# Window-attention block: earlier third-slot operand loads, per-chunk second layer-norm statistics, reordered early ScalarE work, relocated hidden-bias matmuls, and an earlier start of the relative-bias matmuls

A Trainium2 kernel in raw Bass, reviewed for correctness before it was run.

## The reference

~~~python
import numpy as np
import jax
import jax.numpy as jnp
def _softmax(x, axis=-1):
    return jax.nn.softmax(x, axis=axis)
def _gelu(x):
    return jax.nn.gelu(x, approximate=True)
def _silu(x):
    return jax.nn.silu(x)
def _sigmoid(x):
    return jax.nn.sigmoid(x)
def _layernorm(x, axis=-1, eps=1e-05):
    m = jnp.mean(x, axis=axis, keepdims=True)
    v = jnp.var(x, axis=axis, keepdims=True)
    return (x - m) / jnp.sqrt(v + eps)
def _scatter_add(tgt, idx, src, axis=0):
    return tgt.at[idx].add(src)
def _segment_sum(src, seg, n):
    return jax.ops.segment_sum(src, seg, n)
kernel_name = 'mk_conv_seq_d1_conv_nhwc768_r4_406329'
def setup_inputs(seed: int=0):
    np.random.seed(seed)
    _w = jnp.asarray
    def _rec_inputs():
        import jax
        import jax.numpy as jnp
        _gk = jax.random.key(seed)
        x = -0.0002221 + 1 * jax.random.normal(jax.random.fold_in(_gk, 1), (8, 16, 16, 192), jnp.float32)
        return x
    x = _rec_inputs()
    def _L0_conv_setup():
        import jax, jax.numpy as jnp
        import numpy as np
        B, H, W, C = (8, 16, 16, 192)
        HEADS = 12
        KD = C // HEADS
        WS = 14
        MLP_DIM = 768
        EPS = 1e-06
        def layer_norm(x, g, b):
            mu = jnp.mean(x, axis=-1, keepdims=True)
            var = jnp.var(x, axis=-1, keepdims=True)
            return (x - mu) * jax.lax.rsqrt(var + EPS) * g + b
        key = jax.random.key(seed)
        ks = jax.random.split(key, 10)
        s = 0.02
        return {'x': jax.random.normal(ks[0], (B, H, W, C), jnp.float32), 'ln1_g': jnp.ones((C,), jnp.float32), 'ln1_b': jnp.zeros((C,), jnp.float32), 'qkv_w': jax.random.normal(ks[1], (C, 3 * C), jnp.float32) * s, 'qkv_b': jnp.zeros((3 * C,), jnp.float32), 'proj_w': jax.random.normal(ks[2], (C, C), jnp.float32) * s, 'proj_b': jnp.zeros((C,), jnp.float32), 'rel_h': jax.random.normal(ks[3], (2 * WS - 1, KD), jnp.float32) * s, 'rel_w': jax.random.normal(ks[4], (2 * WS - 1, KD), jnp.float32) * s, 'ln2_g': jnp.ones((C,), jnp.float32), 'ln2_b': jnp.zeros((C,), jnp.float32), 'mlp_w1': jax.random.normal(ks[5], (C, MLP_DIM), jnp.float32) * s, 'mlp_b1': jnp.zeros((MLP_DIM,), jnp.float32), 'mlp_w2': jax.random.normal(ks[6], (MLP_DIM, C), jnp.float32) * s, 'mlp_b2': jnp.zeros((C,), jnp.float32)}
    _L0_conv_all = _L0_conv_setup()
    _L0_conv_in = {k: v for k, v in _L0_conv_all.items() if k in ('ln1_g', 'ln1_b', 'qkv_w', 'qkv_b', 'proj_w', 'proj_b', 'rel_h', 'rel_w', 'ln2_g', 'ln2_b', 'mlp_w1', 'mlp_b1', 'mlp_w2', 'mlp_b2')}
    del _L0_conv_all
    return {'x': x, 'L0_conv_ln1_g': _L0_conv_in['ln1_g'], 'L0_conv_ln1_b': _L0_conv_in['ln1_b'], 'L0_conv_qkv_w': _L0_conv_in['qkv_w'], 'L0_conv_qkv_b': _L0_conv_in['qkv_b'], 'L0_conv_proj_w': _L0_conv_in['proj_w'], 'L0_conv_proj_b': _L0_conv_in['proj_b'], 'L0_conv_rel_h': _L0_conv_in['rel_h'], 'L0_conv_rel_w': _L0_conv_in['rel_w'], 'L0_conv_ln2_g': _L0_conv_in['ln2_g'], 'L0_conv_ln2_b': _L0_conv_in['ln2_b'], 'L0_conv_mlp_w1': _L0_conv_in['mlp_w1'], 'L0_conv_mlp_b1': _L0_conv_in['mlp_b1'], 'L0_conv_mlp_w2': _L0_conv_in['mlp_w2'], 'L0_conv_mlp_b2': _L0_conv_in['mlp_b2']}
def reference(x, L0_conv_ln1_g, L0_conv_ln1_b, L0_conv_qkv_w, L0_conv_qkv_b, L0_conv_proj_w, L0_conv_proj_b, L0_conv_rel_h, L0_conv_rel_w, L0_conv_ln2_g, L0_conv_ln2_b, L0_conv_mlp_w1, L0_conv_mlp_b1, L0_conv_mlp_w2, L0_conv_mlp_b2):
    import jax
    import jax.numpy as jnp
    def _L0_conv_ref(x, ln1_g, ln1_b, qkv_w, qkv_b, proj_w, proj_b, rel_h, rel_w, ln2_g, ln2_b, mlp_w1, mlp_b1, mlp_w2, mlp_b2):
        import jax, jax.numpy as jnp
        import numpy as np
        B, H, W, C = (8, 16, 16, 192)
        HEADS = 12
        KD = C // HEADS
        WS = 14
        MLP_DIM = 768
        EPS = 1e-06
        def layer_norm(x, g, b):
            mu = jnp.mean(x, axis=-1, keepdims=True)
            var = jnp.var(x, axis=-1, keepdims=True)
            return (x - mu) * jax.lax.rsqrt(var + EPS) * g + b
        shortcut = x
        h = layer_norm(x, ln1_g, ln1_b)
        pad_h = -H % WS
        pad_w = -W % WS
        hp = jnp.pad(h, ((0, 0), (0, pad_h), (0, pad_w), (0, 0)))
        Hp, Wp = (H + pad_h, W + pad_w)
        nh, nw = (Hp // WS, Wp // WS)
        win = hp.reshape(B, nh, WS, nw, WS, C).transpose(0, 1, 3, 2, 4, 5)
        win = win.reshape(B * nh * nw, WS, WS, C)
        Bw = B * nh * nw
        N = WS * WS
        qkv = win.reshape(Bw, N, C) @ qkv_w + qkv_b
        qkv = qkv.reshape(Bw, N, 3, HEADS, KD).transpose(2, 0, 3, 1, 4)
        qkv = qkv.reshape(3, Bw * HEADS, N, KD)
        q, k, v = (qkv[0], qkv[1], qkv[2])
        scale = KD ** (-0.5)
        attn = jnp.einsum('bnd,bmd->bnm', q * scale, k)
        coords = jnp.arange(WS)[:, None] - jnp.arange(WS)[None, :] + (WS - 1)
        Rh = rel_h[coords]
        Rw = rel_w[coords]
        rq = q.reshape(Bw * HEADS, WS, WS, KD)
        bias_h = jnp.einsum('bhwc,hkc->bhwk', rq, Rh)
        bias_w = jnp.einsum('bhwc,wkc->bhwk', rq, Rw)
        attn = attn.reshape(Bw * HEADS, WS, WS, WS, WS)
        attn = attn + bias_h[..., :, None] + bias_w[..., None, :]
        attn = jax.nn.softmax(attn.reshape(Bw * HEADS, N, N), axis=-1)
        o = attn @ v
        o = o.reshape(Bw, HEADS, WS, WS, KD).transpose(0, 2, 3, 1, 4)
        o = o.reshape(Bw, WS, WS, C) @ proj_w + proj_b
        o = o.reshape(B, nh, nw, WS, WS, C).transpose(0, 1, 3, 2, 4, 5)
        o = o.reshape(B, Hp, Wp, C)[:, :H, :W, :]
        x2 = shortcut + o
        h2 = layer_norm(x2, ln2_g, ln2_b)
        m = jax.nn.gelu(h2 @ mlp_w1 + mlp_b1, approximate=False) @ mlp_w2 + mlp_b2
        return x2 + m
    def _gn(v, G=32, eps=1e-05):
        B_, H_, W_, C_ = v.shape
        g = v.reshape(B_, H_, W_, G, C_ // G)
        m = jnp.mean(g, axis=(1, 2, 4), keepdims=True)
        s = jnp.var(g, axis=(1, 2, 4), keepdims=True)
        return ((g - m) / jnp.sqrt(s + eps)).reshape(v.shape)
    def _ln_c(v, eps=1e-06):
        m = jnp.mean(v, axis=-1, keepdims=True)
        s = jnp.var(v, axis=-1, keepdims=True)
        return (v - m) / jnp.sqrt(s + eps)
    def _ln_t(v, eps=1e-05):
        m = jnp.mean(v, axis=-1, keepdims=True)
        s = jnp.var(v, axis=-1, keepdims=True)
        return (v - m) / jnp.sqrt(s + eps)
    def _to_tokens(v):
        B_, H_, W_, C_ = v.shape
        return v.reshape(B_, H_ * W_, C_)
    def _from_tokens(t, like):
        return t.reshape(like.shape)
    x = _L0_conv_ref(x, L0_conv_ln1_g, L0_conv_ln1_b, L0_conv_qkv_w, L0_conv_qkv_b, L0_conv_proj_w, L0_conv_proj_b, L0_conv_rel_h, L0_conv_rel_w, L0_conv_ln2_g, L0_conv_ln2_b, L0_conv_mlp_w1, L0_conv_mlp_b1, L0_conv_mlp_w2, L0_conv_mlp_b2)
    return x
_drawn_inputs = setup_inputs
def setup_inputs(seed=0):
    import zlib
    import numpy as np
    out = dict(_drawn_inputs(seed))
    spreads = {'L0_conv_ln1_g': (1.0, 0.6),
     'L0_conv_ln1_b': (0.0, 0.8),
     'L0_conv_qkv_b': (0.0, 0.283),
     'L0_conv_proj_b': (0.0, 0.1),
     'L0_conv_ln2_g': (1.0, 0.6),
     'L0_conv_ln2_b': (0.0, 0.8),
     'L0_conv_mlp_b1': (0.0, 0.279),
     'L0_conv_mlp_b2': (0.0, 0.1)}
    factors = {'L0_conv_qkv_w': 6.735, 'L0_conv_rel_h': 8.0, 'L0_conv_rel_w': 8.0}
    for name, (base, spread) in spreads.items():
        noise = np.random.default_rng([zlib.crc32(name.encode()), seed]).standard_normal(out[name].shape)
        drawn = base * np.exp(spread * noise) if base else spread * noise
        out[name] = jnp.asarray(drawn.astype(out[name].dtype))
    for name, factor in factors.items():
        out[name] = (out[name] * factor).astype(out[name].dtype)
    return out
~~~

## The kernel before

This version passed the check below.

Parts that the change does not touch are left out, as marked.

~~~python
from contextlib import ExitStack
import concourse.bass as bass
from concourse import mybir
F32 = mybir.dt.float32
F32R = mybir.dt.float32r
ACT = mybir.ActivationFunctionType
ALU = mybir.AluOpType
AX = mybir.AxisListType
B, H, W, C = 8, 16, 16, 192
HEADS = 12
KD = C // HEADS
WS = 14
MLP = 768
EPS = 1e-6
NIMG = H * W
T = B * NIMG
P = 128
NT = T // P
CHUNK = 512
NCH = T // CHUNK
WIN = WS * WS
HALF = WIN // 2
SIDE = WS * (W - WS)
REST = NIMG - WIN
MAIN = B * WIN
PAIR = 2 * REST
NP = B // 2
PADS = T
KCOLS = T + WIN
R_BIAS = 3 * KD
R_MASK = R_BIAS + 4 * WS
R_MAX = R_MASK + 6
ROWS = R_MAX + 2
MASKED = -1.0e30
A8 = 8
VD = KD + 1
QUAD = 2 * WIN + PAIR
RING = 3
LEAD = 3
# ... lines 40 to 46 left out
def window_attention_block(nc, x, qkv_w, proj_w, mlp_w1, mlp_w2, vectors, rows, rel, kconst, qconst, selector, ident_in, out):
    x_tiles = x.rearrange("b h w c -> (b h w) c").rearrange("(t p) c -> p t c", p=P)
    out_tiles = out.rearrange("b h w c -> (b h w) c").rearrange("(t p) c -> p t c", p=P)
    with ExitStack() as ctx:
# ... lines 51 to 61 left out
        def sem(name):
            return ctx.enter_context(nc.semaphore(name))
        ps = ctx.enter_context(nc.psum_tensor("ps", [P, 8, 512], F32))
# ... lines 65 to 118 left out
        BQKV = 8
        BM1 = 11
        SCL = 17
        BV = 20
# ... lines 123 to 149 left out
        REST_MAX_BANK, MAIN_MAX_BANK = 0, 1
        VALUE_BANKS = (2, 3, 6, 7)
# ... lines 152 to 163 left out
        N_LATE, N_HIDDEN = 6 * 16, 5 * 16
        block = ctx.enter_context(nc.Block())
        @block.sync
        def _(sp):
# ... lines 168 to 170 left out
            sp.dma_start(ident[:], ident_in).then_inc(s["vec_in"], 16)
            sp.dma_start(vec[:], vectors).then_inc(s["vec_in"], 16)
            load_x(1)
            for wt, r0, r1 in ((wq0, 0, P), (wq1, P, C)):
# ... lines 175 to 180 left out
            for j in range(A8):
                sp.dma_start(relc[KD * j:KD * (j + 1)], rel).then_inc(s["rel_in"], 16)
            def lay_constants(slot):
                k, q = kop[slot].bitcast(F32), qop[slot].bitcast(F32)
                for dst, n, c0, w in ((0, B, 0, WIN), (MAIN, NP, WIN, PAIR), (PADS, 1, WIN + PAIR, WIN)):
# ... lines 186 to 188 left out
                for dst, c0, w in ((0, 0, 2 * WIN), (MAIN, 2 * WIN, PAIR)):
                    sp.dma_start(q[R_MASK:ROWS, dst:dst + NP * w].rearrange("p (i t) -> p i t", i=NP),
                                 kst[0:ROWS - R_MASK, c0:c0 + w].unsqueeze(1).to_broadcast([ROWS - R_MASK, NP, w])
                                 ).then_inc(const_in[slot], 16)
            def load_operands(h):
                (tq, rq), (tk, rk) = place(h)
                q, k, sl = qop[h % RING].bitcast(F32), kop[h % RING].bitcast(F32), op_in[h % RING]
# ... lines 196 to 208 left out
                if h == 0:
                    sp.wait_ge(s["bhi_ready"], 8)
                    sp.wait_ge(s["blo_ready"], 8)
                if h == A8:
                    sp.wait_ge(s["bhi_ready"], 16)
                    sp.wait_ge(s["blo_ready"], 16)
                if h < A8:
                    sp.dma_start(q[R_BIAS:R_MASK], bias8[h:h + A8 * (WS - 1) + 1:A8]).then_inc(sl, 16)
                else:
                    n = HEADS - A8
                    for a_ in range(2):
                        r0 = 64 * a_ + h - A8
                        for l in range(2):
                            sp.dma_start(q[R_BIAS + 2 * a_ + l:R_MASK:4], bias4[r0:r0 + n * (WS - 1) + 1:n, l]).then_inc(sl, 16)
            sp.wait_ge(s["kst_in"], 32)
            lay_constants(0)
            lay_constants(1)
            sp.dma_start(wpe0[:], proj_w[0:P]).then_inc(s["wpe_in"], 16)
            sp.dma_start(wpe1[:], proj_w[P:C]).then_inc(s["wpe_in"], 16)
            load_operands(0)
            load_operands(1)
            def load_main_shifts(h):
                sp.wait_ge(s["shift_ready"], 2 * h + 1)
                sp.dma_start(qop[h % RING].bitcast(F32)[R_MAX:ROWS, 0:MAIN], shift[:, h % 2]).then_inc(shift_in[h % 2], 16)
            def load_rest_shifts(h):
                sp.wait_ge(s["shift_ready"], 2 * h + 2)
                sp.dma_start(qop[h % RING].bitcast(F32)[R_MAX:ROWS, MAIN:T], shift_rest[:, h % 2]).then_inc(rest_shift_in[h % 2], 16)
            load_main_shifts(0)
            load_rest_shifts(0)
            sp.wait_ge(s["vshift_ready"], 1)
            sp.wait_ge(s["bhi_ready"], 16)
            sp.wait_ge(s["blo_ready"], 16)
            lay_constants(2)
            for h in range(HEADS):
                if h + 2 < HEADS:
                    load_operands(h + 2)
                if h:
                    load_rest_shifts(h)
                if h + 1 < HEADS:
                    load_main_shifts(h + 1)
                if h == HEADS - 3:
                    for n in range(HEADS - RING, HEADS):
                        sp.wait_ge(op_in[n % RING], operands_loaded(n))
                    for dst, src in ((sel_in[:], selector), (rb[:, 0], rows[0:1, :].to_broadcast([P, C])),
# ... lines 253 to 260 left out
                if h == HEADS - 2:
                    for dst, src in ((wp1[:], proj_w[P:C]), (w10[:], mlp_w1[0:P]), (w11[0:C - P], mlp_w1[P:C]),
                                     (w11[C - P:P], mlp_w1[P:C]), (w2t[:], mlp_w2.rearrange("(m p) c -> p m c", p=P))):
                        sp.dma_start(dst, src).then_inc(s["hidden_in"], 16)
            sp.wait_ge(s["osb_ready"], 2 * HEADS)
            for n, (dst, src) in enumerate(output_rows(HEADS - 1)):
                sp.dma_start(dst, src).then_inc(s["last_out_in"] if n else s["last_den_in"], 16)
            sp.wait_ge(s["rden_ready"], 3)
            for l in range(2):
                sp.dma_start(rd[4 * l:4 * (l + 1), 1].bitcast(F32), den_parts[:, 2, l]).then_inc(s["rd1_in"], 16)
            for t in range(0, NT, 2):
                sp.wait_ge(s["y_ready"], t // 2 + 1)
                sp.dma_start(out_tiles[:, t:t + 2], xn2[:, t:t + 2]).then_inc(s["y_out"], 16)
            sp.wait_ge(s["y_out"], 16 * (NT // 2))
        @block.gpsimd
        def _(pool):
            g = nc.gpsimd
            n_chain = [0]
            def after(ins):
                n_chain[0] += 1
                ins.then_inc(s["chain_pool"], 1)
                pool.wait_ge(s["chain_pool"], n_chain[0])
            def normalise(c):
                pool.wait_ge(x_in[c], 16)
                pool.wait_ge(s["rstd_ready"], c + 1)
                for k in range(4):
                    t = 4 * c + k
                    g.tensor_scalar(xt[:, 4 * c + k], xt[:, 4 * c + k], rstd[:, t:t + 1], nmr[:, t:t + 1],
                                    ALU.mult, ALU.add).then_inc(s["xn_ready"], 1)
            def split_lo(m, c):
                pool.wait_ge(s["hi_ready"], 3 * c + m + 1)
                n = slice(2 * c * WIN, 2 * (c + 1) * WIN)
                g.tensor_tensor(lo[m][:, n].rearrange("p (i h w) -> p i h w", i=2, h=WS).bitcast(F32R),
# ... lines 294 to 296 left out
            def relative_tables():
                pool.wait_ge(s["rel_in"], 16 * A8)
                for d, nh in ((reld8, A8), (reld4, HEADS - A8)):
                    g.tensor_tensor(d[:].rearrange("p a r j -> p (a r) j"),
# ... lines 301 to 306 left out
            for c in range(NCH):
                for m in range(3):
                    split_lo(m, c)
            pool.wait_ge(s["bs_ready"], 1)
            def pads(m, n):
                b_ = bs[:, m:m + 1].to_broadcast([P, WIN])
                g.tensor_copy(hi[m][:, PADS:KCOLS].bitcast(F32R), b_).then_inc(s["pads_ready"], 1)
                pool.wait_ge(s["pads_ready"], 2 * n + 1)
                g.tensor_tensor(lo[m][:, PADS:KCOLS].bitcast(F32R), b_, hi[m][:, PADS:KCOLS],
                                ALU.subtract).then_inc(s["pads_ready"], 1)
            pads(1, 0)
            pads(2, 1)
            def store_heads_output(h):
                pool.wait_ge(s["osb_ready"], 2 * (h + 1))
                for dst, src in output_rows(h):
                    pool.dma_start(dst, src).then_inc(o_in[h % 2], 16)
            for h in range(HEADS - 2):
                store_heads_output(h)
            pool.wait_ge(s["late_in"], N_LATE)
            g.tensor_tensor(rb[:, 0], rb[:, 0], vshift[:], ALU.add).then_inc(s["rb_ready"], 1)
            pool.wait_ge(s["rb_ready"], 1)
            for c in range(NCH):
                g.tensor_tensor(xres[:, 4 * c:4 * c + 4], xres[:, 4 * c:4 * c + 4],
                                rb[:, 0:1].to_broadcast([P, 4, C]), ALU.add).then_inc(s["xpb_ready"], 1)
            store_heads_output(HEADS - 2)
            pool.wait_ge(s["b1_done"], 1)
            g.tensor_scalar(w10[:], w10[:], vec[:, G2A:G2A + 1], None, ALU.mult).then_inc(s["w1_scaled"], 1)
            g.tensor_scalar(w11[:], w11[:], vec[:, G2B:G2B + 1], None, ALU.mult).then_inc(s["w1_scaled"], 1)
            pool.wait_ge(s["w1_high"], 2)
            g.tensor_tensor(w10l[:], w10[:], w10h[:], ALU.subtract).then_inc(s["w1_split"], 1)
            pool.wait_ge(s["w1_split"], 1)
            g.tensor_tensor(w11l[:], w11[0:C - P], w11s[0:C - P], ALU.subtract).then_inc(s["w1_split"], 1)
            pool.wait_ge(s["w1_split"], 2)
            for t in range(NT):
                if t % (NT // 2) == 0:
                    pool.wait_ge(s["st2_rstd"], t // (NT // 2) + 1)
                g.tensor_scalar(xn2[:, t], xres[:, t], rstd[:, t:t + 1], nmr[:, t:t + 1],
                                ALU.mult, ALU.add).then_inc(s["xn2_ready"], 1)
                if t % 4 == 3:
                    c = t // 4
                    pool.wait_ge(s["xn2_ready"], t + 1)
                    g.tensor_tensor(xres[:, 4 * c:4 * c + 4], xres[:, 4 * c:4 * c + 4],
                                    rb[:, 1:2].to_broadcast([P, 4, C]), ALU.add).then_inc(s["xb2_ready"], 1)
        @block.scalar
        def _(act):
            a = nc.scalar
            def std_of(c):
                act.wait_ge(s["var_ready"], c + 1)
                a.activation(std[:, 4 * c:4 * c + 4], var[:, 4 * c:4 * c + 4], ACT.Sqrt).then_inc(s["std_ready"], 1)
            def channels0(c):
                act.wait_ge(s["tp_done"], 2 * c + 1)
                a.activation(ht0[:, c * CHUNK:(c + 1) * CHUNK], ps[:, c % 2, :], ACT.Identity,
                             scale=vec[:, G1A:G1A + 1], bias=vec[:, B1A:B1A + 1]).then_inc(s["ht0_ready"], 1)
            def unit(m, c):
                u = 3 * c + m
                act.wait_ge(s["proj_done"], u + 1)
                a.activation(xf[m][:, c * CHUNK:(c + 1) * CHUNK], ps[:, 4 + u % 4, :], ACT.Identity,
                             scale=vec[:, SCL + m:SCL + m + 1], bias=bs[:, m:m + 1]).then_inc(s["xf_ready"], 1)
            act.wait_ge(s["vec_in"], 2 * 16)
            for c in range(NCH):
                std_of(c)
            act.wait_ge(s["bs_ready"], 1)
            for c in range(NCH):
                channels0(c)
                for m in range(3):
                    unit(m, c)
                    if c == NCH - 1:
                        act.wait_ge(s["xf_ready"], 3 * c + m + 1)
                        for o, i in rest_views(hi[m], xf[m]):
                            a.copy(o.bitcast(F32R), i).then_inc(s["rest_hi_ready"], 1)
            def bias_hi(v):
                act.wait_ge(s["bias_done"], v + 1)
                for src, high, _ in bias_views(v):
                    o = a.copy(high.bitcast(F32R), src)
                o.then_inc(s["bhi_ready"], 1)
            for v in range(8):
                bias_hi(v)
# ... lines 384 to 405 left out
            def exp_group(h, gi):
                n = 6 * h + gi
                act.wait_ge(s["st_done"], n + 1)
                if h == 0 and gi == 0:
                    act.wait_ge(s["blo_ready"], 16)
                b0 = 2 + 2 * (n % 2)
                if gi < 4:
                    k = 4 * h + gi
                    if k >= 2:
                        act.wait_ge(s["pv_done"], 6 * ((k - 2) // 4) + (k - 2) % 4 + 1)
                    a.activation(pm[:, gi % 2], ps[0:HALF, b0:b0 + 2, 0:2 * WIN], ACT.Exp).then_inc(s["exp_done"], 1)
                elif gi == 4:
                    if h:
                        act.wait_ge(s["pv_done"], 6 * h)
                    a.activation(ppad[:], ps[0:HALF, b0:b0 + 2, 0:B * REST], ACT.Exp).then_inc(s["exp_done"], 1)
                else:
                    a.activation(prest[:], ps[0:PAIR, b0, 0:B * REST], ACT.Exp).then_inc(s["exp_done"], 1)
            def main_output(h):
                if h >= 2:
                    act.wait_ge(o_in[h % 2], 5 * 16 * (h // 2))
                act.wait_ge(s["pv_done"], 6 * h + 4)
                a.copy(osb[:, h % 2, 0:2 * WIN], ps[:, 6, 0:2 * WIN]).then_inc(s["osb_ready"], 1)
# ... lines 428 to 434 left out
            for h in range(HEADS):
                for gi in range(6):
# ... lines 437 to 439 left out
                    if gi == (10 - LEAD) // 2 and h + 1 < HEADS:
                        main_shifts(h + 1)
                    if gi == (14 - LEAD) // 2 and h + 1 < HEADS:
                        rest_shifts(h + 1)
                main_output(h)
            rest_output(HEADS - 1)
            act.wait_ge(s["w1_scaled"], 2)
            a.copy(w10h[:], w10[:]).then_inc(s["w1_high"], 1)
            a.copy(w11s[:], w11[:]).then_inc(s["w1_high"], 1)
            def second_std(k):
                n = slice(NT // 2 * k, NT // 2 * (k + 1))
                act.wait_ge(s["st2_var"], k + 1)
                a.activation(std[:, n], var[:, n], ACT.Sqrt).then_inc(s["st2_std"], 1)
            def second_channels(c):
                if c >= 2:
                    act.wait_ge(s["m1_done"], 6 * (c - 1))
                act.wait_ge(s["tp2_done"], 2 * c + 1)
                a.copy(h2h[:, c % 2], ps[:, 6 + c % 2, :]).then_inc(s["h2h_ready"], 1)
                act.wait_ge(s["tp2_done"], 2 * c + 2)
                a.copy(h2s[0:C - P, c % 2], ps[0:C - P, c % 2, :]).then_inc(s["h2h_ready"], 1)
            second_std(0)
            second_channels(0)
            second_std(1)
            for c in range(NCH):
                for m in range(6):
                    n = 6 * c + m
                    act.wait_ge(s["m1_done"], n + 1)
                    if c >= 2 and m == 0:
                        act.wait_ge(s["m2_done"], 2 * (c - 1))
                    a.activation(gl[:, c % 2, m], ps[:, 2 + n % 2, :], ACT.Gelu,
                                 bias=b1[:, m:m + 1]).then_inc(s["gl_ready"], 1)
                    if m == 3 and c + 1 < NCH:
                        second_channels(c + 1)
        @block.vector
        def _(dve):
            v_ = nc.vector
            n_chain = [0]
            def after(ins):
                n_chain[0] += 1
                ins.then_inc(s["chain_dve"], 1)
                dve.wait_ge(s["chain_dve"], n_chain[0])
            def stats_of(src, tiles):
# ... lines 482 to 486 left out
                after(o)
            def rstd_of(t0, t1):
                after(v_.reciprocal(rstd[:, t0:t1], std[:, t0:t1]))
                return v_.scalar_tensor_tensor(nmr[:, t0:t1], mv[:, t0:t1, 0], -1.0, rstd[:, t0:t1], ALU.mult, ALU.mult)
# ... lines 491 to 495 left out
            dve.wait_ge(s["vec_in"], 2 * 16)
            v_.tensor_tensor(bs[:], vec[:, BQKV:BQKV + 3], vec[:, SCL:SCL + 3], ALU.mult).then_inc(s["bs_ready"], 1)
            def early_stats(c):
                dve.wait_ge(x_in[c], 16)
                stats_of(lambda t: xt[:, t], range(4 * c, 4 * c + 4))
                v_.tensor_scalar(var[:, 4 * c:4 * c + 4], mv[:, 4 * c:4 * c + 4, 1], EPS, None,
                                 ALU.add).then_inc(s["var_ready"], 1)
            def early_rstd(c):
                dve.wait_ge(s["std_ready"], c + 1)
                rstd_of(4 * c, 4 * c + 4).then_inc(s["rstd_ready"], 1)
            def channels1(c):
                dve.wait_ge(s["tp_done"], 2 * c + 2)
                v_.tensor_scalar(ht1[:, c * CHUNK:(c + 1) * CHUNK], ps[0:64, 2 + c % 2, :], vec[0:64, G1B:G1B + 1],
                                 vec[0:64, B1B:B1B + 1], ALU.mult, ALU.add).then_inc(s["ht1_ready"], 1)
            def split_hi(m, c):
                dve.wait_ge(s["xf_ready"], 3 * c + m + 1)
                v_.tensor_copy(hi[m][:, 2 * c * WIN:2 * (c + 1) * WIN].rearrange("p (i h w) -> p i h w", i=2, h=WS).bitcast(F32R),
                               natural(xf[m], 2 * c, 2)[:, :, 0:WS, 0:WS]).then_inc(s["hi_ready"], 1)
            def window_order(c):
                dve.wait_ge(s["ht0_ready"], c + 1)
                dve.wait_ge(s["ht1_ready"], c + 1)
                for kc, (ht, r) in enumerate(((ht0, P), (ht1, C - P))):
                    v_.tensor_copy(htw[kc][0:r, 2 * c * WIN:2 * (c + 1) * WIN].rearrange("p (i h w) -> p i h w", i=2, h=WS),
                                   natural(ht, 2 * c, 2)[:, :, 0:WS, 0:WS]).then_inc(s["htw_ready"], 1)
                if c == NCH - 1:
                    for kc, (ht, r) in enumerate(((ht0, P), (ht1, C - P))):
                        for o, i in rest_views(htw[kc][0:r], ht):
                            v_.tensor_copy(o, i).then_inc(s["htw_ready"], 1)
            early_stats(0)
            for c in range(1, NCH):
# ... lines 526 to 540 left out
            v_.tensor_copy(vb[:, 0], vec[:, BV:BV + 1].to_broadcast([P, P]))
            v_.tensor_copy(vb[:, 1], vec[:, BV + 1:BV + 2].to_broadcast([P, P])).then_inc(s["vb_ready"], 1)
            def bias_lo(v):
                dve.wait_ge(s["bhi_ready"], v + 1)
                if v == 8:
                    dve.wait_ge(s["v_done"], 10)
                for src, high, low in bias_views(v):
                    o = v_.tensor_tensor(low.bitcast(F32R), src, high, ALU.subtract)
                o.then_inc(s["blo_ready"], 1)
            for v in range(8):
                bias_lo(v)
            def maxima(h, n):
# ... lines 553 to 556 left out
                if n < B:
                    v_.tensor_reduce(nmax[0:HALF, h % 2, 2 * n:2 * n + 2],
                                     ps[0:HALF, bank, 0:2 * WIN].rearrange("p (t k) -> p t k", t=2),
                                     AX.X, ALU.max, negate=True).then_inc(s["max_ready"], 1)
                else:
                    p_ = 2 * B + n - B
                    v_.tensor_reduce(nmax[:, h % 2, p_:p_ + 1], ps[0:PAIR, bank, 0:PAIR + WIN],
                                     AX.X, ALU.max, negate=True).then_inc(s["max_ready"], 1)
            def maxima_parts(high, low, m, n_done):
                dve.wait_ge(s["max_ready"], n_done)
                after(v_.tensor_copy(high.bitcast(F32R), m))
                v_.tensor_tensor(low.bitcast(F32R), m, high, ALU.subtract).then_inc(s["parts_ready"], 1)
            def reciprocal_parts(k):
                after(v_.reciprocal(den[:, k], den[:, k]))
                high, low = den_parts[:, k, 0], den_parts[:, k, 1]
                after(v_.tensor_copy(high.bitcast(F32R), den[:, k]))
                v_.tensor_tensor(low.bitcast(F32R), den[:, k], high, ALU.subtract).then_inc(s["rden_ready"], 1)
            for h in range(HEADS):
                for n in range(B):
                    maxima(h, n)
                    if h == 0 and n >= 6:
                        bias_lo(n + 2)
                p_ = parts[:, h % 2]
                maxima_parts(p_[:, 0:2 * B], p_[:, 2 * B:4 * B], nmax[0:HALF, h % 2, 0:2 * B], 12 * h + B)
                for n in range(B, 12):
                    maxima(h, n)
                    if h == 0:
                        bias_lo(n + 2)
                p_ = parts_rest[:, h % 2]
                maxima_parts(p_[:, 0:NP], p_[:, NP:2 * NP], nmax[:, h % 2, 2 * B:2 * B + NP], 12 * (h + 1))
                if h == 0:
                    bias_lo(14)
                    bias_lo(15)
                if h == HEADS - 2:
                    dve.wait_ge(o_in[0], 5 * 16 * A8 // 2)
                    dve.wait_ge(o_in[1], 5 * 16 * A8 // 2)
                    for k in range(2):
                        reciprocal_parts(k)
            def tokens_of(ap, j):
                n = natural(ap, 2 * j, 2)
                return n[:, :, 0:WS, 0:WS], n[:, :, 0:WS, WS:W], n[:, :, WS:H, :]
            def in_quadrant(ap):
                r = ap[:, 2 * WIN:QUAD].rearrange("p (i t) -> p i t", i=2)
                return (ap[:, 0:2 * WIN].rearrange("p (i h w) -> p i h w", i=2, h=WS),
                        r[:, :, 0:SIDE].rearrange("p i (h w) -> p i h w", h=WS),
                        r[:, :, SIDE:REST].rearrange("p i (h w) -> p i h w", w=W))
            def normalise(k, j):
                dst, src, n = ((on0, ot0, P), (on1, ot1, C - P))[k]
                dve.wait_ge(s["bc_done"], 4 * k + j + 1)
                for d, x1, x2 in zip(tokens_of(dst[0:n], j), in_quadrant(src[0:n, QUAD * j:QUAD * (j + 1)]),
                                     in_quadrant(ps[0:n, spread_bank(j), :])):
                    o = v_.tensor_tensor(d, x1, x2, ALU.mult)
                o.then_inc(s["on_ready"], 1)
            def residual_of_eight(u):
                dve.wait_ge(s["pr8_done"], u + 1)
                dve.wait_ge(s["xpb_ready"], u // 2 + 1)
                v_.tensor_tensor(xres[:, 2 * u:2 * u + 2], ps[:, u % 2, 0:2 * C].rearrange("p (k c) -> p k c", k=2),
                                 xres[:, 2 * u:2 * u + 2], ALU.add).then_inc(s["res_ready"], 1)
            dve.wait_ge(s["late_in"], N_LATE)
            v_.tensor_copy(sel[:], sel_in[:]).then_inc(s["sel_ready"], 1)
            for j in range(4):
                normalise(0, j)
            dve.wait_ge(s["b1_done"], 1)
            v_.tensor_tensor(b1[:], ps[:, 1, 0:6], vec[:, BM1:BM1 + 6], ALU.add).then_inc(s["b1_ready"], 1)
            for u in range(NT // 2):
                residual_of_eight(u)
            dve.wait_ge(o_in[0], 5 * 16 * HEADS // 2)
            dve.wait_ge(o_in[1], 5 * 16 * (HEADS // 2 - 1))
            dve.wait_ge(s["last_den_in"], 16)
            reciprocal_parts(2)
            dve.wait_ge(s["last_out_in"], 4 * 16)
            def residual(c):
                for u in (2 * c, 2 * c + 1):
                    dve.wait_ge(s["pr_done"], u + 1)
                    dve.wait_ge(s["res_ready"], u + 1)
                    v_.tensor_tensor(xres[:, 2 * u:2 * u + 2], ps[:, 2 + u % 4, 0:2 * C].rearrange("p (k c) -> p k c", k=2),
                                     xres[:, 2 * u:2 * u + 2], ALU.add).then_inc(s["x2_ready"], 1)
                for u in (2 * c, 2 * c + 1):
                    dve.wait_ge(s["x2_ready"], u + 1)
                    for t in (2 * u, 2 * u + 1):
                        o = v_.bn_stats(stats[:, t], xres[:, t])
                after(o)
                for t in range(4 * c, 4 * c + 4):
                    o = v_.bn_aggr(mv[:, t], stats[:, t])
                if c % 2:
                    after(o)
                    n = slice(4 * c - 4, 4 * c + 4)
                    v_.tensor_scalar(var[:, n], mv[:, n, 1], EPS, None, ALU.add).then_inc(s["st2_var"], 1)
            def second_rstd(k):
                dve.wait_ge(s["st2_std"], k + 1)
                rstd_of(NT // 2 * k, NT // 2 * (k + 1)).then_inc(s["st2_rstd"], 1)
            normalise(1, 0)
            normalise(1, 1)
            residual(0)
            normalise(1, 2)
            residual(1)
            normalise(1, 3)
            second_rstd(0)
            def second_channels_lo(c):
                dve.wait_ge(s["h2h_ready"], 2 * c + 2)
                if c >= 2:
                    dve.wait_ge(s["m1_done"], 6 * (c - 1))
                v_.tensor_tensor(h2l[:, c % 2], ps[:, 6 + c % 2, :], h2h[:, c % 2], ALU.subtract).then_inc(s["h2l_ready"], 1)
                v_.tensor_tensor(h2s[C - P:P, c % 2], ps[0:C - P, c % 2, :], h2s[0:C - P, c % 2],
                                 ALU.subtract).then_inc(s["h2l_ready"], 1)
            def results(c):
                for u in (2 * c, 2 * c + 1):
                    dve.wait_ge(s["m2_done"], u + 1)
                    dve.wait_ge(s["xb2_ready"], c + 1)
                    v_.tensor_tensor(xn2[:, 2 * u:2 * u + 2], ps[:, 4 + u % 2, 0:2 * C].rearrange("p (k c) -> p k c", k=2),
                                     xres[:, 2 * u:2 * u + 2], ALU.add).then_inc(s["y_ready"], 1)
            residual(2)
            second_channels_lo(0)
            residual(3)
            second_rstd(1)
            second_channels_lo(1)
            second_channels_lo(2)
            results(0)
            second_channels_lo(3)
            for c in range(1, NCH):
                results(c)
        @block.tensor
        def _(pe):
            mm = nc.tensor.matmul
            pe.wait_ge(s["vec_in"], 2 * 16)
            def transposes(c, src, ready, done, banks, evac, n):
# ... lines 683 to 692 left out
            def project(c):
# ... lines 694 to 697 left out
                for m in range(3):
                    u = 3 * c + m
                    if u >= 4:
                        pe.wait_ge(s["xf_ready"], u - 3)
                    for k, (wt, ht) in enumerate(((wq0, ht0), (wq1, ht1))):
                        o = mm(ps[:, 4 + u % 4, :], wt[:, P * m:P * (m + 1)], ht[:, cols], start=(k == 0), stop=(k == 1))
                    o.then_inc(s["proj_done"], 1)
            def early_src(c, k):
                return xt[:, 4 * c + k]
            for c in range(NCH):
                transposes(c, early_src, s["xn_ready"], s["tp_done"], (0, 2), (s["ht0_ready"], s["ht1_ready"]), 1)
                if c:
                    project(c - 1)
            project(NCH - 1)
            def relative_bias(v):
                kind, b = v // 4, v % 4
                if v == 0:
                    pe.wait_ge(s["reld_ready"], 2)
                    pe.wait_ge(s["xf_ready"], 12)
                if v >= 4:
                    pe.wait_ge(s["blo_ready"], v - 3)
                if v in (10, 11):
                    pe.wait_ge(s["v_ready"], 10)
                table, nh = (reld8, A8) if kind < 2 else (reld4, HEADS - A8)
                table = table[:, kind % 2].rearrange("p r j -> p (r j)")
                part = slice(0, 112) if kind < 2 else slice(0, 56) if kind == 2 else slice(64, 120)
                src = natural(xf0 if kind < 2 else xf2, 0, B)
                for j in range(4):
                    idx = 4 * b + j
                    shift0 = WS - 1 - idx % WS
                    r = src[:, :, idx, :] if kind in (0, 2) else src[:, :, :, idx]
                    o = mm(ps[part, 4 + v % 4, P * j:P * (j + 1)], table[:, shift0 * nh:(shift0 + WS) * nh], r,
                           start=True, stop=True)
                o.then_inc(s["bias_done"], 1)
            for v in range(8):
                relative_bias(v)
            def values(u):
                if u == 0:
                    pe.wait_ge(s["ht0_ready"], NCH)
                    pe.wait_ge(s["ht1_ready"], NCH)
                    pe.wait_ge(s["htw_ready"], 2 * NCH + 4)
                if u in (2, 3):
                    pe.wait_ge(s["blo_ready"], u + 5)
                if u >= 4:
                    pe.wait_ge(s["v_ready"], u - 3)
# ... lines 743 to 748 left out
            def values_bias():
# ... lines 750 to 752 left out
                mm(ps[:, 2, 0:C], vb[:, 0], wpe0[:], start=True, stop=False)
                mm(ps[:, 2, 0:C], vb[0:C - P, 1], wpe1[:], start=False, stop=True).then_inc(s["vshift_done"], 1)
            for u in range(4):
                values(u)
# ... lines 757 to 792 left out
            def weights(h, gi):
# ... lines 794 to 799 left out
                if n >= 2:
                    pe.wait_ge(s["exp_done"], n - 1)
                if h == 0 and gi < 2:
                    pe.wait_ge(s["blo_ready"], 16)
                if gi < 4:
                    for i in range(2):
# ... lines 806 to 820 left out
            def sums(h, gi):
                pe.wait_ge(s["exp_done"], 6 * h + gi + 1)
                if gi == 0 and h:
                    pe.wait_ge(s["osb_ready"], 2 * h - 1)
# ... lines 825 to 843 left out
            def spread(k, j):
# ... lines 845 to 850 left out
                if k == 0 and j >= 2:
                    pe.wait_ge(s["on_ready"], j - 1)
                elif k and j < 2:
                    pe.wait_ge(s["res_ready"], NT // 2)
                elif k:
                    pe.wait_ge(s["on_ready"], 4 + j - 1)
                mm(ps[0:n, spread_bank(j), :], sel[0:2 * heads, k, 0:n], rd[0:2 * heads, k, QUAD * j:QUAD * (j + 1)],
                   start=True, stop=True).then_inc(s["bc_done"], 1)
            def shift_of_hidden():
                pe.wait_ge(s["hidden_in"], N_HIDDEN)
                pe.wait_ge(s["on_ready"], 4)
                for m in range(6):
                    mm(ps[:, 1, m:m + 1], w10[:, P * m:P * (m + 1)], vec[:, B2A:B2A + 1], start=True, stop=False)
                    o = mm(ps[:, 1, m:m + 1], w11[0:C - P, P * m:P * (m + 1)], vec[0:C - P, B2B:B2B + 1], start=False, stop=True)
                o.then_inc(s["b1_done"], 1)
            def projection_of_eight(u):
                pe.wait_ge(s["on_ready"], 4)
                if u == 1:
                    pe.wait_ge(s["b1_ready"], 1)
                if u >= 2:
                    pe.wait_ge(s["res_ready"], u - 1)
                for k in range(2):
                    t = 2 * u + k
                    o = mm(ps[:, u % 2, C * k:C * (k + 1)], on0[:, P * t:P * (t + 1)], wp0[:], start=True, stop=True)
                o.then_inc(s["pr8_done"], 1)
            def scores_for_maxima(g):
                h, n = g // 12 + 1, g % 12
                if n == 10 and h < HEADS:
# ... lines 879 to 897 left out
            for h in range(HEADS):
                for gi in range(6):
# ... lines 900 to 902 left out
                    if gi:
                        sums(h, gi - 1)
                    elif h:
                        sums(h - 1, 5)
                    scores_for_maxima(g + 1)
                    if h == HEADS - 1:
                        if gi < 4:
                            spread(0, gi)
                        elif gi == 4:
                            shift_of_hidden()
                            projection_of_eight(0)
                        else:
                            projection_of_eight(1)
            sums(HEADS - 1, 5)
            for u in range(2, NT // 2):
                projection_of_eight(u)
            def projection(c):
                for u in (2 * c, 2 * c + 1):
                    if u == 0:
                        pe.wait_ge(s["exp_done"], 6 * HEADS)
                        pe.wait_ge(s["hidden_in"], N_HIDDEN)
                    if u >= 4:
                        pe.wait_ge(s["x2_ready"], u - 3)
                    pe.wait_ge(s["on_ready"], 4 + c + 1)
                    for k in range(2):
                        t = 2 * u + k
                        o = mm(ps[:, 2 + u % 4, C * k:C * (k + 1)], on1[:, P * t:P * (t + 1)], wp1[:], start=True, stop=True)
                    o.then_inc(s["pr_done"], 1)
            spread(1, 0)
            spread(1, 1)
# ... lines 933 to 939 left out
            def second_transposes(c):
                if c == 0:
                    pe.wait_ge(s["osb_ready"], 2 * HEADS)
                    pe.wait_ge(s["on_ready"], 8)
                transposes(c, late_src, s["xn2_ready"], s["tp2_done"], (6, 0), (s["h2h_ready"], s["h2l_ready"]), 2)
            def hidden(c):
# ... lines 946 to 961 left out
            def second_layer(c):
                pe.wait_ge(s["gl_ready"], 6 * (c + 1))
                for u in (2 * c, 2 * c + 1):
                    if u == 0:
                        pe.wait_ge(s["x2_ready"], NT // 2)
                    if u >= 2:
                        pe.wait_ge(s["y_ready"], u - 1)
# ... lines 969 to 1008 left out
def kernel(**inputs):
# ... lines 1010 to 1044 left out
    args = {n: nc.dram_tensor(f"in_{n}", a.shape, _mybir.dt.from_np(a.dtype), kind="ExternalInput").ap()
            for n, a in arrays.items()}
    args["out"] = nc.dram_tensor("out_0", (B, H, W, C), _mybir.dt.float32, kind="ExternalOutput").ap()
# ... lines 1048 to 1051 left out
~~~

## The change

The change shortens waits at the phase borders of the kernel. The third operand slot is laid and loaded as soon as its storage is free. ScalarE evacuates the next chunk's transposes before it finishes the current chunk's projections, and the relative-bias matmuls start once the query tensor `xf0` is complete. The second layer norm works in four chunks instead of two halves. The reciprocals of the denominators are spread over two heads, and the hidden-layer bias shift moves to PSUM bank 2 after the eight-head projections, so that it no longer holds up bank 1.

~~~diff
--- before.py
+++ after.py
@@ -226,8 +226,12 @@
             sp.dma_start(wpe0[:], proj_w[0:P]).then_inc(s["wpe_in"], 16)
             sp.dma_start(wpe1[:], proj_w[P:C]).then_inc(s["wpe_in"], 16)
             load_operands(0)
             load_operands(1)
+            sp.wait_ge(s["bias_done"], 8)
+            sp.wait_ge(s["htw_ready"], 2 * NCH + 4)
+            lay_constants(2)
+            load_operands(2)
             def load_main_shifts(h):
                 sp.wait_ge(s["shift_ready"], 2 * h + 1)
                 sp.dma_start(qop[h % RING].bitcast(F32)[R_MAX:ROWS, 0:MAIN], shift[:, h % 2]).then_inc(shift_in[h % 2], 16)
             def load_rest_shifts(h):
@@ -235,13 +239,10 @@
                 sp.dma_start(qop[h % RING].bitcast(F32)[R_MAX:ROWS, MAIN:T], shift_rest[:, h % 2]).then_inc(rest_shift_in[h % 2], 16)
             load_main_shifts(0)
             load_rest_shifts(0)
             sp.wait_ge(s["vshift_ready"], 1)
-            sp.wait_ge(s["bhi_ready"], 16)
-            sp.wait_ge(s["blo_ready"], 16)
-            lay_constants(2)
             for h in range(HEADS):
-                if h + 2 < HEADS:
+                if h and h + 2 < HEADS:
                     load_operands(h + 2)
                 if h:
                     load_rest_shifts(h)
                 if h + 1 < HEADS:
@@ -337,10 +338,10 @@
             pool.wait_ge(s["w1_split"], 1)
             g.tensor_tensor(w11l[:], w11[0:C - P], w11s[0:C - P], ALU.subtract).then_inc(s["w1_split"], 1)
             pool.wait_ge(s["w1_split"], 2)
             for t in range(NT):
-                if t % (NT // 2) == 0:
-                    pool.wait_ge(s["st2_rstd"], t // (NT // 2) + 1)
+                if t % 4 == 0:
+                    pool.wait_ge(s["st2_rstd"], t // 4 + 1)
                 g.tensor_scalar(xn2[:, t], xres[:, t], rstd[:, t:t + 1], nmr[:, t:t + 1],
                                 ALU.mult, ALU.add).then_inc(s["xn2_ready"], 1)
                 if t % 4 == 3:
                     c = t // 4
@@ -365,11 +366,13 @@
             act.wait_ge(s["vec_in"], 2 * 16)
             for c in range(NCH):
                 std_of(c)
             act.wait_ge(s["bs_ready"], 1)
+            channels0(0)
             for c in range(NCH):
-                channels0(c)
                 for m in range(3):
+                    if m == 2 and c + 1 < NCH:
+                        channels0(c + 1)
                     unit(m, c)
                     if c == NCH - 1:
                         act.wait_ge(s["xf_ready"], 3 * c + m + 1)
                         for o, i in rest_views(hi[m], xf[m]):
@@ -446,9 +449,9 @@
             act.wait_ge(s["w1_scaled"], 2)
             a.copy(w10h[:], w10[:]).then_inc(s["w1_high"], 1)
             a.copy(w11s[:], w11[:]).then_inc(s["w1_high"], 1)
             def second_std(k):
-                n = slice(NT // 2 * k, NT // 2 * (k + 1))
+                n = slice(4 * k, 4 * (k + 1))
                 act.wait_ge(s["st2_var"], k + 1)
                 a.activation(std[:, n], var[:, n], ACT.Sqrt).then_inc(s["st2_std"], 1)
             def second_channels(c):
                 if c >= 2:
@@ -457,10 +460,12 @@
                 a.copy(h2h[:, c % 2], ps[:, 6 + c % 2, :]).then_inc(s["h2h_ready"], 1)
                 act.wait_ge(s["tp2_done"], 2 * c + 2)
                 a.copy(h2s[0:C - P, c % 2], ps[0:C - P, c % 2, :]).then_inc(s["h2h_ready"], 1)
             second_std(0)
+            second_std(1)
             second_channels(0)
-            second_std(1)
+            second_std(2)
+            second_std(3)
             for c in range(NCH):
                 for m in range(6):
                     n = 6 * c + m
                     act.wait_ge(s["m1_done"], n + 1)
@@ -577,8 +582,13 @@
                     if h == 0 and n >= 6:
                         bias_lo(n + 2)
                 p_ = parts[:, h % 2]
                 maxima_parts(p_[:, 0:2 * B], p_[:, 2 * B:4 * B], nmax[0:HALF, h % 2, 0:2 * B], 12 * h + B)
+                if h in (HEADS - 3, HEADS - 2):
+                    k = h - HEADS + 3
+                    for par in range(2):
+                        dve.wait_ge(o_in[par], 5 * 16 * 2 * (k + 1))
+                    reciprocal_parts(k)
                 for n in range(B, 12):
                     maxima(h, n)
                     if h == 0:
                         bias_lo(n + 2)
@@ -586,13 +596,8 @@
                 maxima_parts(p_[:, 0:NP], p_[:, NP:2 * NP], nmax[:, h % 2, 2 * B:2 * B + NP], 12 * (h + 1))
                 if h == 0:
                     bias_lo(14)
                     bias_lo(15)
-                if h == HEADS - 2:
-                    dve.wait_ge(o_in[0], 5 * 16 * A8 // 2)
-                    dve.wait_ge(o_in[1], 5 * 16 * A8 // 2)
-                    for k in range(2):
-                        reciprocal_parts(k)
             def tokens_of(ap, j):
                 n = natural(ap, 2 * j, 2)
                 return n[:, :, 0:WS, 0:WS], n[:, :, 0:WS, WS:W], n[:, :, WS:H, :]
             def in_quadrant(ap):
@@ -615,16 +620,16 @@
             dve.wait_ge(s["late_in"], N_LATE)
             v_.tensor_copy(sel[:], sel_in[:]).then_inc(s["sel_ready"], 1)
             for j in range(4):
                 normalise(0, j)
-            dve.wait_ge(s["b1_done"], 1)
-            v_.tensor_tensor(b1[:], ps[:, 1, 0:6], vec[:, BM1:BM1 + 6], ALU.add).then_inc(s["b1_ready"], 1)
             for u in range(NT // 2):
                 residual_of_eight(u)
             dve.wait_ge(o_in[0], 5 * 16 * HEADS // 2)
             dve.wait_ge(o_in[1], 5 * 16 * (HEADS // 2 - 1))
             dve.wait_ge(s["last_den_in"], 16)
             reciprocal_parts(2)
+            dve.wait_ge(s["b1_done"], 1)
+            v_.tensor_tensor(b1[:], ps[:, 2, 0:6], vec[:, BM1:BM1 + 6], ALU.add).then_inc(s["b1_ready"], 1)
             dve.wait_ge(s["last_out_in"], 4 * 16)
             def residual(c):
                 for u in (2 * c, 2 * c + 1):
                     dve.wait_ge(s["pr_done"], u + 1)
@@ -637,22 +642,22 @@
                         o = v_.bn_stats(stats[:, t], xres[:, t])
                 after(o)
                 for t in range(4 * c, 4 * c + 4):
                     o = v_.bn_aggr(mv[:, t], stats[:, t])
-                if c % 2:
-                    after(o)
-                    n = slice(4 * c - 4, 4 * c + 4)
-                    v_.tensor_scalar(var[:, n], mv[:, n, 1], EPS, None, ALU.add).then_inc(s["st2_var"], 1)
-            def second_rstd(k):
-                dve.wait_ge(s["st2_std"], k + 1)
-                rstd_of(NT // 2 * k, NT // 2 * (k + 1)).then_inc(s["st2_rstd"], 1)
+                after(o)
+                n = slice(4 * c, 4 * c + 4)
+                v_.tensor_scalar(var[:, n], mv[:, n, 1], EPS, None, ALU.add).then_inc(s["st2_var"], 1)
+            def second_rstd(c):
+                dve.wait_ge(s["st2_std"], c + 1)
+                rstd_of(4 * c, 4 * (c + 1)).then_inc(s["st2_rstd"], 1)
             normalise(1, 0)
             normalise(1, 1)
             residual(0)
             normalise(1, 2)
+            second_rstd(0)
             residual(1)
             normalise(1, 3)
-            second_rstd(0)
+            second_rstd(1)
             def second_channels_lo(c):
                 dve.wait_ge(s["h2h_ready"], 2 * c + 2)
                 if c >= 2:
                     dve.wait_ge(s["m1_done"], 6 * (c - 1))
@@ -666,10 +671,11 @@
                     v_.tensor_tensor(xn2[:, 2 * u:2 * u + 2], ps[:, 4 + u % 2, 0:2 * C].rearrange("p (k c) -> p k c", k=2),
                                      xres[:, 2 * u:2 * u + 2], ALU.add).then_inc(s["y_ready"], 1)
             residual(2)
             second_channels_lo(0)
+            second_rstd(2)
             residual(3)
-            second_rstd(1)
+            second_rstd(3)
             second_channels_lo(1)
             second_channels_lo(2)
             results(0)
             second_channels_lo(3)
@@ -710,11 +716,11 @@
                     project(c - 1)
             project(NCH - 1)
             def relative_bias(v):
                 kind, b = v // 4, v % 4
-                if v == 0:
+                if v % 8 == 0:
                     pe.wait_ge(s["reld_ready"], 2)
-                    pe.wait_ge(s["xf_ready"], 12)
+                    pe.wait_ge(s["xf_ready"], 10 if v == 0 else 12)
                 if v >= 4:
                     pe.wait_ge(s["blo_ready"], v - 3)
                 if v in (10, 11):
                     pe.wait_ge(s["v_ready"], 10)
@@ -857,17 +863,15 @@
                 mm(ps[0:n, spread_bank(j), :], sel[0:2 * heads, k, 0:n], rd[0:2 * heads, k, QUAD * j:QUAD * (j + 1)],
                    start=True, stop=True).then_inc(s["bc_done"], 1)
             def shift_of_hidden():
                 pe.wait_ge(s["hidden_in"], N_HIDDEN)
-                pe.wait_ge(s["on_ready"], 4)
+                pe.wait_ge(s["exp_done"], 6 * HEADS)
                 for m in range(6):
-                    mm(ps[:, 1, m:m + 1], w10[:, P * m:P * (m + 1)], vec[:, B2A:B2A + 1], start=True, stop=False)
-                    o = mm(ps[:, 1, m:m + 1], w11[0:C - P, P * m:P * (m + 1)], vec[0:C - P, B2B:B2B + 1], start=False, stop=True)
+                    mm(ps[:, 2, m:m + 1], w10[:, P * m:P * (m + 1)], vec[:, B2A:B2A + 1], start=True, stop=False)
+                    o = mm(ps[:, 2, m:m + 1], w11[0:C - P, P * m:P * (m + 1)], vec[0:C - P, B2B:B2B + 1], start=False, stop=True)
                 o.then_inc(s["b1_done"], 1)
             def projection_of_eight(u):
                 pe.wait_ge(s["on_ready"], 4)
-                if u == 1:
-                    pe.wait_ge(s["b1_ready"], 1)
                 if u >= 2:
                     pe.wait_ge(s["res_ready"], u - 1)
                 for k in range(2):
                     t = 2 * u + k
@@ -908,20 +912,19 @@
                     if h == HEADS - 1:
                         if gi < 4:
                             spread(0, gi)
                         elif gi == 4:
-                            shift_of_hidden()
                             projection_of_eight(0)
                         else:
                             projection_of_eight(1)
             sums(HEADS - 1, 5)
             for u in range(2, NT // 2):
                 projection_of_eight(u)
+            shift_of_hidden()
             def projection(c):
                 for u in (2 * c, 2 * c + 1):
                     if u == 0:
-                        pe.wait_ge(s["exp_done"], 6 * HEADS)
-                        pe.wait_ge(s["hidden_in"], N_HIDDEN)
+                        pe.wait_ge(s["b1_ready"], 1)
                     if u >= 4:
                         pe.wait_ge(s["x2_ready"], u - 3)
                     pe.wait_ge(s["on_ready"], 4 + c + 1)
                     for k in range(2):
~~~

## The check

The check is the build for the chip, then a run in the instruction-level simulator with its race detector on. The run must end, and the outputs must be finite and agree with the reference within bounds. The ways it can end:

A. it passes
B. a data race: two accesses to the same memory (SBUF, PSUM or DRAM) that nothing orders, a PSUM bank conflict among them
C. a semaphore race: a wait that different increments can meet, or an increment or clear that is not ordered with a wait and can change what the wait sees
D. deadlock or hang: instructions wait on each other for ever, whether the build finds the cycle, the simulator stops, or the run times out
E. NaN or inf turns up in an output or on the way
F. wrong values: finite, but they differ from the reference by more than the check allows
G. a read of memory that was never written or still holds another tile's data, or an access out of bounds
H. the build refuses the kernel: no space, an operand or instruction that the hardware rules do not allow, or a check of the builder such as low-precision accumulation
I. the chip stops the program with an error

## The review, before the run

**Relative bias start (least trust).** `relative_bias(v)` now waits `xf_ready` for `10 if v == 0 else 12`, and the 12 applies only at `v == 8`. As data this is right. ScalarE issues units in order u = 3c+m, so 10 means `unit(0, 3)` is done, and kinds 0 and 1 read only `xf0`.

The old 12 also protected PSUM, because both users share banks 4 to 7:
- Projection: `ps[:, 4 + u % 4, :]`, so u = 8, 9, 10, 11 use banks 4, 5, 6, 7.
- Bias: `ps[part, 4 + v % 4, ...]`, so v = 0, 1, 2, 3 use banks 4, 5, 6, 7.

Bank 4 needs `xf_ready` 9 and bank 5 needs 10; both are covered. Bank 6 is read by `unit(1, 3)` and needs 11. Bank 7 is read by `unit(2, 3)` and needs 12.

For v = 2 and v = 3 no wait supplies these. `blo_ready` is waited on only `if v >= 4`, and `reld_ready` comes from Pool's tables, whose visible input wait is `rel_in`. PE order places the bias after `project(3)` but says nothing of ScalarE's reads.

After `xf_ready` 10, ScalarE still has the `rest_views` copies for m = 0, then `unit(1, 3)`, more copies, then `unit(2, 3)`. PE meanwhile runs only the eight matmuls of v = 0 and 1 before writing bank 6 over partitions 0–111, and four more before bank 7. So a TensorE write and a ScalarE read of the same bytes are unordered. The Trainium skill's PSUM page says such a pair in one bank and quadrant collides and is not arbitrated.

**Slot 2.** `lay_constants(2)` and `load_operands(2)` now follow `bias_done >= 8` and `htw_ready >= 12`, in place of `vshift_ready` and `bhi/blo_ready` 16. These fit storage shared with `xf0` and `ht0/ht1`. The earlier operand loads need complete hi/lo parts, which suggests the splits are done. The allocation is not shown, so this is a second, smaller race risk. Head 8 keeps its own waits on 16.

**ScalarE reorder.** `channels0(c + 1)` before `unit(2, c)` needs `transposes(c + 1)`, which PE issues before `project(c)`. `unit(0, c)` has already waited on that project, so there is no cycle.

**Second statistics.** `st2_var`, `st2_std` and `st2_rstd` each receive four increments, and the waits are k+1, c+1 and `t // 4 + 1`. Slices are four columns wide and disjoint. ScalarE's `second_std(2)` follows `second_channels(0)`, and DVE's `second_rstd(2)` follows `second_channels_lo(0)`; these can progress. `residual(c)` now runs `after(o)` before every `var`. Pool now writes `xn2` chunk 0 before `normalise(1, 3)`, which is safe unless `xn2` shares storage with that step's inputs. The allocation is hidden.

**Hidden bias in bank 2.** PE waits `exp_done` 72, so the exp reads of banks 2 to 5 are over. DVE reads after `b1_done`, and `projection(0)` waits `b1_ready` before reusing bank 2. Its dropped waits were already taken by PE in `shift_of_hidden`. Projections of eight use banks 0 and 1 after `on_ready` 4, so dropping `b1_ready` at u = 1 is safe. Pool, ScalarE and DVE waiting later on `b1_done` form no cycle.

**Reciprocals.** `o_in[par] >= 160`, then 320, matches two, then four, heads of each parity at 5 × 16. A later head of that parity cannot add early, since `main_output(h)` waits `5 * 16 * (h // 2)` before its output is ready to store. `rden_ready` still reaches 3.

**Numerics, shapes, build.** Operand forms are unchanged apart from slices and the bank index. No new dtype or tensor appears.

Chances: A 4%, B 89%, C 1%, D 2%, E 0.5%, F 2%, G 0.5%, H 0.5%, I 0.5%.

Forecast: B

## The result

The version failed with a data race.

~~~text
PsumBankConflict: PSUM bank conflict (core 0): PE WRITE(ps) and the earlier Activation READ(ps) both use PSUM bank 6, partitions 0-31, and nothing orders them: the earlier instruction is Activation instruction #21 and engine PE is only synchronized with Activation instructions through #18. Two engines may not access one 2048-byte PSUM bank within the same 32-partition quadrant at the same time, reads included and whether or not their bytes overlap (here partitions 0-127 on Activation and 0-111 on PE): the bank is one single-ported RAM per partition and the hardware does not arbitrate. On trn2 the NEFF runs to completion and NRT reports TRAINIUM_NC_ERROR_TYPE_PSUM_COLLISION (NRT_EXEC_COMPLETED_WITH_ERR, code 1004), a colliding read can return corrupted data and a colliding Activation or DVE write is mostly dropped; measured for every pairing of a PE write, an Activation read or write and a DVE read or write in one block, clean across quadrants and across banks. Order the two with a semaphore wait, or put them on different banks. (neuron-cc's scheduler fences such pairs, in a pass concourse does not run; Tile serializes the accesses to each PSUM bank.)
Prior Instruction I-564 : ACT Activation wait:S[proj_done]>=11 out=[dt.float32@xf1_102_set+1536:[[2048, 128], [1, 512]]] in=[dt.float32@ps_set+3072:[[4096, 128], [1, 512]], dt.float32@bs_52_set+1:[[3, 128], [1, 1]], dt.float32@vec_50_set+18:[[32, 128], [1, 1]], 0] func=ActivationFunctionType.Identity  update:S[xf_ready]++1
Current Instruction I-1957 :  PE Matmult out=[dt.float32@ps_set+3072:[[4096, 112], [1, 128]]] in=[dt.float32@xf0_100_set+128:[[2048, 128], [256, 8], [1, 16]], dt.float32@reld8_106_set+40:[[432, 128], [1, 112]]] start_tensor_calc=True stop_tensor_calc=True tile_size=(128, 128) tile_position=(0, 0) 
~~~

## The repair

A later version passed the same check. Against the failing version:

~~~diff
--- before.py
+++ after.py
@@ -711,21 +711,22 @@
             def early_src(c, k):
                 return xt[:, 4 * c + k]
             for c in range(NCH):
                 transposes(c, early_src, s["xn_ready"], s["tp_done"], (0, 2), (s["ht0_ready"], s["ht1_ready"]), 1)
                 if c:
                     project(c - 1)
             project(NCH - 1)
             def relative_bias(v):
                 kind, b = v // 4, v % 4
-                if v % 8 == 0:
+                if v == 0:
                     pe.wait_ge(s["reld_ready"], 2)
-                    pe.wait_ge(s["xf_ready"], 10 if v == 0 else 12)
+                if v < 4:
+                    pe.wait_ge(s["xf_ready"], max(10, 9 + v))
                 if v >= 4:
                     pe.wait_ge(s["blo_ready"], v - 3)
                 if v in (10, 11):
                     pe.wait_ge(s["v_ready"], 10)
                 table, nh = (reld8, A8) if kind < 2 else (reld4, HEADS - A8)
                 table = table[:, kind % 2].rearrange("p r j -> p (r j)")
                 part = slice(0, 112) if kind < 2 else slice(0, 56) if kind == 2 else slice(64, 120)
                 src = natural(xf0 if kind < 2 else xf2, 0, B)
                 for j in range(4):
~~~

## Why

**The fault.** In the failing version `relative_bias(v)` waits `pe.wait_ge(s["xf_ready"], 10 if v == 0 else 12)`, and only under `if v % 8 == 0:`. So PE waits for 10 at v = 0 and does not wait for 12 until v = 8. As data this is enough: `src` is `xf0` for kinds 0 and 1, and `xf0` is complete after `unit(0, 3)`, the tenth increment. The old wait for 12 at v = 0 did a second job. It ensured that ScalarE had finished reading PSUM banks 4 to 7 before PE wrote to them again.

**The arithmetic.** The projection writes `ps[:, 4 + u % 4, :]` with u = 3c + m, and `unit` reads the same bank. For the last users u = 8, 9, 10, 11 the banks are 4, 5, 6, 7, and their reads are over at `xf_ready` 9, 10, 11, 12. The bias writes `ps[part, 4 + v % 4, ...]`, so v = 0, 1, 2, 3 take banks 4, 5, 6, 7. A wait for 10 covers v = 0 and 1. For v = 2 and 3 there is no wait at all, because `blo_ready` is awaited only from v = 4. PE's earlier waits in `project` go up to `u - 3` = 8.

**The message.**
- The ScalarE instruction waits `proj_done` >= 11, so u = 10, which is `unit(1, 3)`. Its input starts at element 3072 of `ps`, and 3072 / 512 = bank 6. Its output is `xf1` at 1536 = 3 × 512.
- The PE instruction also writes at 3072. It reads `xf0` at offset 128, which is row 8, and the table at 40 = 5 × 8, where 5 = 13 − 8. That is `idx` 8, so b = 2 and j = 0, the first matmul of v = 2.
- The number 18 fits a count from one. Four `std_of`, `channels0(0)` and three rounds of four instructions make 17, and `unit(0, 3)` is the 18th. The two copies implied by `2 * NCH + 4` increments of `htw_ready` put `unit(1, 3)` at 21. `rest_views` itself is not shown, so this count is a consistency check and no more.

PE therefore knew of ScalarE's work through `unit(0, 3)` only, while the read of bank 6 came three instructions later. The two accesses overlap in bytes as well as in bank.

**The repair.** The lines that cure it are `if v < 4:` and `pe.wait_ge(s["xf_ready"], max(10, 9 + v))`. They give 10, 10, 11, 12 for v = 0 to 3, so each bank is written only after its last `unit` read. The `max` keeps 10 at v = 0, where the bank alone would need 9 but `xf0` needs 10. This is real ordering, not a silenced check, and the early start for v = 0 and 1 is kept.

Dropping the waits at v = 8 loses nothing. PE has taken 12 at v = 3, which also covers the later reads of `xf2`, and it took `reld_ready` 2 at v = 0.

The rest of the change (slot 2, ScalarE order, four-chunk statistics, reciprocals, bank 2) is untouched by the repair. It passed in the repaired version.

**Not settled.** The printed message reports one conflict, on bank 6. The same gap on bank 7 at v = 3 follows from the code but no run shows it. Nothing shows whether the two accesses would overlap in time on a chip.

## On a chip

Yes, when the timing brings the two together: the Trainium skill's PSUM page says that a TensorE write and a ScalarE read in one bank and quadrant are not arbitrated, raise `PSUM_COLLISION` (status 1004) and mostly spoil the read, which here would corrupt `xf1`. By the code, a PE write that simply landed before the read would also replace projection results with bias values. How often this would happen was not run.

## The review in hindsight

The review was right, and it named the bank that the tool then reported. The deciding step was to ask what else the old wait for 12 had protected, then to list both users of banks 4 to 7 with numbers: "Bank 6 is read by `unit(1, 3)` and needs 11. Bank 7 is read by `unit(2, 3)` and needs 12." It then checked that no other wait on PE, such as `blo_ready` "only `if v >= 4`", supplies these values.

Its second suspicion, slot 2, was left as a smaller risk because the allocation is not shown; the repaired version keeps that part and passes.

One sentence is loose: "Pool, ScalarE and DVE waiting later on `b1_done` form no cycle." In the visible lines ScalarE waits on `w1_scaled`, which Pool raises after its own wait on `b1_done`. The conclusion is unaffected.

## What to carry to other kernels

When a wait is lowered because its data is ready earlier, also list which buffers the old value was keeping free. For rotating PSUM banks, write down the last access to each bank by another engine, read or write, and the semaphore value that ends it, then check that a wait covers every new access. A semaphore value that proves the inputs are complete need not prove that another engine has finished reading the output bank, and on PSUM even another engine's read in the same bank and quadrant must be ordered.
